# Resampled squared MLP, convolution and two-way selective scan over images

A Trainium2 kernel in Tile, and a series of changes to it. Each change is traced through the code, then its result is given.

`front` normalises an image, widens it to 100 by 100, applies a squared layer, narrows it again and convolves it into `xs` and `z` in DRAM; `scan` runs the recurrence in 8 steps of 6 blocks of 4 units per image; `finish` normalises, gates and projects the result. While `scan` runs, `front` of the next image and then `finish` of the previous one are generators stepped in three slots per unit, each yield's kind (plain, `LIGHT`, `VEC`, `FILL`, `WAIT`) saying which slot may resume it. A third generator, `all_work`, prepares `delta` and `dtu` for coming blocks through `task`. In `scan` the matmuls accumulate in PSUM tiles with tags `bank`, `g` and `y`, `decay` fills the PSUM tags `da0` and `da1`, and `piece` hands out work buffers, either `b2` tiles or one of eight slices of a tile `wide`. Tile orders the accesses by the order in which the code issues them, and, while `beating` is set, stores given to `later` are issued only when `send` takes them from `put_off`.

## The inputs

The reference program's inputs, by name, type and shape:

~~~text
x: float32 [16, 64, 64, 96]
L0_conv_W1: float32 [384, 96]
L0_conv_b1: float32 [384]
L0_conv_W2: float32 [96, 384]
L0_conv_b2: float32 [96]
L0_conv_coef: float32 [384, 3]
L1_conv_in_proj_w: float32 [384, 96]
L1_conv_conv_w: float32 [192, 1, 3, 3]
L1_conv_conv_b: float32 [192]
L1_conv_x_proj_weight: float32 [4, 38, 192]
L1_conv_dt_projs_weight: float32 [4, 192, 6]
L1_conv_dt_projs_bias: float32 [4, 192]
L1_conv_A_logs: float32 [768, 16]
L1_conv_Ds: float32 [768]
L1_conv_out_norm_w: float32 [192]
L1_conv_out_norm_b: float32 [192]
L1_conv_out_proj_w: float32 [96, 192]
~~~

## The kernel

This version passes the check below. Parts that the changes do not touch are left out, as marked.

~~~python
from contextlib import ExitStack
import numpy as np
import concourse.bass as bass
import concourse.tile as tile
from concourse import mybir
from concourse._compat import with_exitstack
F32 = mybir.dt.float32
AF = mybir.ActivationFunctionType
ALU = mybir.AluOpType
AX = mybir.AxisListType
PSUM = bass.MemoryType.PSUM
C = 96
HW = 64
L = HW * HW
UPS = 100
PP = 25
PG = 5
HB = 3
DI = 2 * C
NS = 16
ND = 4
RANK = 6
T = 1024
NT = L // T
NQ = 4
QT = T // NQ
TB = 512
GEPS = 1e-5
NEPS = 1e-5
BOTH = "natural_log_exp_and_others"
WAIT = -1
VEC = -2
LIGHT = -3
FILL = -4
# ... lines 35 to 39 left out
):
    nc = tc.nc
    B = x.shape[0]
    const = ctx.enter_context(tc.tile_pool(name="const", bufs=1))
    dram = ctx.enter_context(tc.tile_pool(name="dram", bufs=2, space=bass.MemoryType.DRAM))
    dimg = ctx.enter_context(tc.tile_pool(name="dimg", bufs=3, space=bass.MemoryType.DRAM))
    def load(src, name):
        t = const.tile(list(src.shape), F32, name=name)
        nc.sync.dma_start(out=t, in_=src)
        return t
# ... lines 50 to 62 left out
    zwt_s = const.tile([C, DI], F32, name="zwt_s")
    nc.sync.dma_start(out=zwt_s, in_=inpt[:, DI:2 * DI])
    half_s = const.tile([128, 128], F32, name="half_s")
    nc.vector.tensor_scalar(half_s, ident_s, 0.5, None, ALU.mult)
    nc.vector.tensor_scalar(dtw_s, dtw_s, 0.5, None, ALU.mult)
    one_s = const.tile([128, 1], F32, name="one_s")
    nc.gpsimd.memset(one_s, 1.0)
    eps_g = const.tile([128, 1], F32, name="eps_g")
    nc.gpsimd.memset(eps_g, GEPS)
    eps_n = const.tile([128, 1], F32, name="eps_n")
    nc.gpsimd.memset(eps_n, NEPS)
    mean_s = const.tile([128, C], F32, name="mean_s")
    nc.gpsimd.memset(mean_s, 1.0 / DI)
    w2c_s = const.tile([128, HB, C], F32, name="w2c_s")
    mt_s = const.tile([C, C], F32, name="mt_s")
    cb_s = const.tile([C, 1], F32, name="cb_s")
    wtap_s = const.tile([C, 9, DI], F32, name="wtap_s")
    pd_s = const.tile([128, 2, DI], F32, name="pd_s")
    ow_s = const.tile([128, 2, C], F32, name="ow_s")
    ob_s = const.tile([128, 2, C], F32, name="ob_s")
    ro_s = const.tile([128, C], F32, name="ro_s")
    with tc.tile_pool(name="setup", bufs=1) as sp, tc.tile_pool(name="setup_ps", bufs=1, space=PSUM) as spp:
        w1_r = sp.tile([128, HB, C], F32, name="w1_r")
        nc.sync.dma_start(out=w1_r, in_=w1)
        w2_r = sp.tile([128, HB, C], F32, name="w2_r")
        nc.sync.dma_start(out=w2_r, in_=w2t)
        cf = sp.tile([128, HB, 3], F32, name="cf")
        nc.sync.dma_start(out=cf, in_=coef)
        b2_r = sp.tile([C, 1], F32, name="b2_r")
        nc.sync.dma_start(out=b2_r, in_=b2)
        w2c1 = sp.tile([128, HB, C], F32, name="w2c1")
        cv = sp.tile([128, HB], F32, name="cv")
# ... lines 95 to 100 left out
        m_ps = spp.tile([C, C], F32, name="m_ps")
# ... lines 102 to 104 left out
        cb_ps = spp.tile([C, 1], F32, name="cb_ps")
# ... lines 106 to 108 left out
        inx = sp.tile([C, DI], F32, name="inx")
        nc.sync.dma_start(out=inx, in_=inpt[:, 0:DI])
        cw = sp.tile([C, 9, DI], F32, name="cw")
# ... lines 112 to 116 left out
        dsk_r = sp.tile([128, 2, ND], F32, name="dsk_r")
        nc.sync.dma_start(out=dsk_r, in_=dsk)
        dsum = sp.tile([128, 2], F32, name="dsum")
        nc.vector.tensor_reduce(dsum, dsk_r, AX.X, ALU.add)
        nc.vector.memset(dsum[0:64, 1:2], 1.0)
        on_r = sp.tile([128, 2, 2], F32, name="on_r")
        nc.sync.dma_start(out=on_r[:, :, 0], in_=onw)
        nc.sync.dma_start(out=on_r[:, :, 1], in_=onb)
        op_r = sp.tile([128, 2, C], F32, name="op_r")
# ... lines 126 to 135 left out
    b16 = ctx.enter_context(tc.tile_pool(name="b16", bufs=1))
    b18 = ctx.enter_context(tc.tile_pool(name="b18", bufs=1))
    b16b = ctx.enter_context(tc.tile_pool(name="b16b", bufs=1))
    b2p = ctx.enter_context(tc.tile_pool(name="b2", bufs=4))
    small = ctx.enter_context(tc.tile_pool(name="small", bufs=1))
    lin = const.tile([C, C], F32, name="lin")
    banks = []
    put_off, beating = [], []
    def later(*args, **kwargs):
        if beating:
            put_off.append((args, kwargs))
        else:
            nc.sync.dma_start(*args, **kwargs)
    def send(kept=0):
        while len(put_off) > kept:
            args, kwargs = put_off.pop(0)
            nc.sync.dma_start(*args, **kwargs)
    def bank(shape, name):
        return banks[-1].tile(shape, F32, name=name, tag="bank")
    ring, taken, fixed = [], [0], ("y0", "u0", "yu", "z0", "zx", "rx", "sq0", "o")
    def piece(shape, name):
        if not ring or name in ("t2", "sd", "sq1", "yz"):
            return b2p.tile(shape, F32, name=name, tag="piece")
        if name in fixed:
            at = fixed.index(name)
        else:
            at = taken[0] % len(ring)
            taken[0] += 1
        t = ring[at][0:shape[0], 0:int(np.prod(shape[1:]))]
        return t if len(shape) == 2 else t.rearrange("p (a b) -> p a b", b=shape[2])
    def widen_ring(pool, tag):
        wide = pool.tile([128, 8, TB], F32, name="wide", tag=tag)
        ring[:] = [wide[:, i, :] for i in range(8)]
    ycol0 = {}
    def fetch_ycol0(mi, k):
        if mi not in ycol0:
            ycol0[mi] = b16b.tile([128, L], F32, name="ycol0", tag="b16b")
        cols = slice(TB * k, TB * k + TB)
        nc.sync.dma_start(out=ycol0[mi][:, cols], in_=image[mi]["y"][1, 0:128, cols])
    def parts(out, in_, n=4, start=nc.sync.dma_start):
        step = L // n
        for i in range(n):
            start(out=out[:, step * i:step * i + step], in_=in_[:, step * i:step * i + step])
    def norm(xt, s=None):
        if s is None:
            s = small.tile([C, 8], F32, name="gs")
            for t in range(8):
                junk = piece([C, TB], "junk")
                nc.scalar.activation(junk, xt[:, TB * t:TB * t + TB], AF.Identity, accum_out=s[:, t:t + 1])
                if t < 7:
                    yield LIGHT
        m_ps = bank([C, 8], "m_ps")
        nc.tensor.matmul(m_ps, lhsT=gmask_s, rhs=s, start=True, stop=True)
        yield
        junk8 = small.tile([C, 8], F32, name="junk8")
        nmean = small.tile([C, 1], F32, name="nmean")
        nc.scalar.activation(junk8, m_ps, AF.Identity, scale=-1.0, accum_out=nmean)
        s2 = small.tile([C, 8], F32, name="gs2")
        for t in range(8):
            junk = piece([C, TB], "junk")
            nc.scalar.activation(
                junk, xt[:, TB * t:TB * t + TB], AF.Square, bias=nmean, accum_out=s2[:, t:t + 1]
            )
            if t < 7:
                yield LIGHT
        v_ps = bank([C, 8], "v_ps")
        nc.tensor.matmul(v_ps, lhsT=gmask_s, rhs=s2, start=True, stop=True)
        yield
        var = small.tile([C, 1], F32, name="var")
        nc.scalar.activation(junk8, v_ps, AF.Identity, accum_out=var)
        rg = small.tile([C, 1], F32, name="rg")
        nc.scalar.activation(var, var, AF.Ln, bias=eps_g[0:C])
        nc.scalar.activation(rg, var, AF.Exp, scale=-0.5)
        nb = small.tile([C, 1], F32, name="nb")
        nc.scalar.activation(nb, nmean, AF.Identity, scale=rg)
        return rg, nb
    def front(mi):
        x_h = x[mi]
        widen_ring(b16b, "b16b")
        made = image[mi] = {
            "xs": dimg.tile([3, 128, L], F32, name="xs_d"),
            "z": dimg.tile([DI, L], F32, name="z_d"),
            "x1": dimg.tile([C, L], F32, name="x1_d"),
        }
        xt = b16.tile([C, L], F32, name="xt", tag="b16")
# ... lines 221 to 230 left out
        def fetch_x(cg):
            xr = []
            for i in range(2):
                t = piece([128, 8, HW], "xr")
                for a in range(2):
                    c0 = 48 * a + 16 * cg + 8 * i
                    nc.sync.dma_start(out=t[64 * a:64 * a + 64], in_=x_h[:, c0:c0 + 8, :])
                xr.append(t)
            return xr
        asked = [fetch_x(0), fetch_x(1)]
        yield VEC
        shift = small.tile([C, 1], F32, name="shift")
        nc.vector.tensor_add(shift, k_ps, cb_s)
        nc.vector.tensor_add(lin, lin_ps, ident_s[0:C, 0:C])
        s_d = dram.tile([UPS, HW, C], F32, name="s_d")
        def widen(t1, g):
            ps = bank([C, PG, UPS], "xu_ps")
            for p in range(PG):
                nc.tensor.matmul(
                    ps[:, p, :], lhsT=t1[:, PG * g + p, :], rhs=up_s[0:HW, :], start=True, stop=True
                )
            return ps
        def normed(ps):
            xu = piece([C, PG, UPS], "xu")
            nc.scalar.activation(xu, ps, AF.Identity, scale=rg, bias=nb)
            return xu
        t2 = []
        def narrow():
            d_ps = bank([128, PG * C], "d_ps")
            for a in range(2):
                nc.tensor.matmul(
                    d_ps[64 * a:64 * a + 64], lhsT=down_s, rhs=t2[a].rearrange("q p c -> q (p c)"),
                    start=True, stop=True, skip_group_check=True,
                )
            t2.clear()
            return d_ps
        def stow(sd, row):
            for a in range(2):
                later(
                    out=s_d[row + PG * a:row + PG * a + PG].rearrange("p j c -> j p c"),
                    in_=sd[64 * a:64 * a + 64].rearrange("j (p c) -> j p c", c=C),
                )
        def keep_o(o_ps):
            t2.append(piece([UPS, PG, C], "t2"))
            nc.scalar.copy(t2[-1], o_ps)
# ... lines 276 to 291 left out
        for p0 in range(0, UPS, PP):
            t1 = b18.tile([HW, PP, C], F32, name="t1", tag="b18")
# ... lines 294 to 311 left out
            for g in range(PP // PG):
# ... lines 313 to 315 left out
                def grow(j):
                    h_ps.append(bank([128, PG * UPS], "h_ps"))
                    nc.tensor.matmul(
                        h_ps[j], lhsT=w1t_s[:, 128 * j:128 * (j + 1)],
                        rhs=xu.rearrange("c p q -> c (p q)"), start=True, stop=True,
                    )
                def square(j):
                    hsq.append(piece([128, PG * UPS], "hsq"))
                    nc.scalar.activation(hsq[j], h_ps[j], AF.Square, bias=b1_s[:, j:j + 1])
                empty(p0)
# ... lines 326 to 331 left out
                if more:
                    xu_ps = widen(t1, g + 1)
                elif p0 + PP < UPS:
                    asked += [fetch_x(0), fetch_x(1)]
                yield
# ... lines 337 to 340 left out
                for p in range(PG):
                    for j in range(HB):
# ... lines 343 to 345 left out
                        )
                if len(t2) == 2:
                    rows.append(row - 2 * PG)
                    d_ps = narrow()
                yield
        empty(p0)
        rows.append(row - PG)
        d_ps = narrow()
        yield
        empty(p0)
        def fetch_s(first, n):
            t = b18.tile([UPS, n, C], F32, name="s", tag="b18")
            for k in range(0, n, 8):
                nc.sync.dma_start(out=t[:, k:k + 8, :], in_=s_d[:, first + k:first + k + 8, :])
                if k in (8, 24) and k + 8 < n:
                    yield
            return t, first
        JS = 40
        yield
        send()
        s, s_first = yield from fetch_s(0, JS)
        x1 = xt
        x1v = x1.rearrange("c (h w) -> c h w", w=HW)
        sums = small.tile([C, 8], F32, name="gs")
        done = {}
        def put(j0):
            nc.scalar.activation(
                x1v[:, :, j0:j0 + 8], done.pop(j0).rearrange("c w h -> c h w"), AF.Identity, bias=shift,
                accum_out=sums[:, j0 // 8:j0 // 8 + 1],
            )
        for j0 in range(0, HW, 8):
            if j0 - 16 in done:
                put(j0 - 16)
            if j0 == JS:
                s, s_first = yield from fetch_s(JS, HW - JS)
                yield
            done[j0] = bank([C, 8, HW], "e_ps")
            nc.tensor.matmul(
                done[j0].rearrange("c w h -> c h w"), lhsT=lin, rhs=x1v[:, :, j0:j0 + 8], start=True, stop=False,
                skip_group_check=True,
            )
            for j in range(8):
                nc.tensor.matmul(
                    done[j0][:, j, :], lhsT=s[:, j0 + j - s_first, :], rhs=down_s, start=False, stop=True,
                    skip_group_check=True,
                )
            if j0 < HW - 8:
                yield LIGHT
            else:
                yield
        put(HW - 16)
        yield LIGHT
        put(HW - 8)
        def hand_on(k):
            cols = slice(L // 4 * k, L // 4 * (k + 1))
            later(out=made["x1"][:, cols], in_=x1[:, cols])
        hand_on(0)
        hand_on(1)
        rg, nb = yield from norm(x1, sums)
        xgp = b18.tile([C, HW + 2, HW + 2], F32, name="xgp", tag="b18")
        for edge in (xgp[:, 0, :], xgp[:, HW + 1, :], xgp[:, 1:HW + 1, 0], xgp[:, 1:HW + 1, HW + 1]):
            nc.vector.memset(edge, 0.0)
        for t in range(8):
# ... lines 409 to 412 left out
            if t in (0, 2):
                hand_on(2 + t // 2)
            yield LIGHT
        ring.clear()
        for i, n, tiles, both in ((1, 64, 4, 4), (0, 128, 8, 0)):
            col = b16.tile([128, tiles * TB], F32, name="col", tag="b16")
            halves = [(n * k, t0) for k, t0 in enumerate((0, both)[:128 // n])]
            turned = None
            def turn(t, row, z):
                nc.scalar.copy(
                    col.rearrange("c (w h) -> c w h", w=HW)[:, :, 8 * t:8 * t + 8],
                    row.rearrange("c (h w) -> c w h", w=HW),
                )
                for p, t0 in halves:
                    cols = slice(TB * (t + t0), TB * (t + t0) + TB)
                    nc.sync.dma_start(out=made["xs"][2 * i, 0:n, cols], in_=row[p:p + n])
                    nc.sync.dma_start(out=made["z"][128 * i:128 * i + n, cols], in_=z[p:p + n])
            for t in range(tiles):
                c_ps = bank([128, 8, HW], "c_ps")
                if turned is not None:
                    turn(*turned)
                for tap in range(9):
# ... lines 435 to 471 left out
    def finish(mi):
        y_d, xs_d, z_d, x1_d = (image[mi][k] for k in ("y", "xs", "z", "x1"))
        send()
        widen_ring(b18, "b18")
        if mi not in ycol0:
            for k in range(8):
                fetch_ycol0(mi, k)
        ycol = [ycol0.pop(mi), b16.tile([64, L], F32, name="ycol1", tag="b16")]
# ... lines 480 to 484 left out
        def fetch_y(t):
            cols = slice(TB * t, TB * t + TB)
            y0, u0, yu = piece([128, TB], "y0"), piece([128, TB], "u0"), piece([128, TB], "yu")
            nc.sync.dma_start(out=y0, in_=y_d[0, 0:128, cols])
            nc.sync.dma_start(out=u0, in_=xs_d[0, :, cols])
            nc.sync.dma_start(out=yu[0:64], in_=y_d[0, 128:DI, cols])
            nc.sync.dma_start(out=yu[64:128], in_=xs_d[2, 0:64, cols])
            return y0, u0, yu
        def centre(t, ob, n):
            oc = slice(128 * ob, 128 * ob + n)
            y_ps = bank([n, 8, HW], "yc")
            y0, u0, yu = into
            for i, (w, of) in enumerate(((pmat_s[:, 0, oc], y0), (pd_s[:, 0, oc], u0), (pd_s[:, 1, oc], yu))):
                nc.tensor.matmul(
                    y_ps, lhsT=w, rhs=of.rearrange("c (h w) -> c h w", w=HW), start=(i == 0), stop=False
                )
            for i in range(2):
                nc.tensor.matmul(
                    y_ps.rearrange("c h w -> c w h"), lhsT=pmat_s[0:128 if i == 0 else 64, i, oc],
                    rhs=ycol[i].rearrange("c (w h) -> c w h", h=HW)[:, :, 8 * t:8 * t + 8],
                    start=False, stop=(i == 1),
                )
            return y_ps.rearrange("c h w -> c (h w)")
        def squared(yc, n):
            sq = piece([128, TB], "sq0" if n == 128 else "sq1")
            nc.scalar.activation(sq[0:n], yc, AF.Square)
            return sq
        def scaled(yc, z, n):
            yz = piece([n, TB], "yz")
            nc.vector.tensor_mul(yz, yc, z)
            return yz
        def rooted(o_ps, r, z0, zx, rx):
            nc.vector.tensor_mul(rx[0:C], o_ps, r)
            e_ps = bank([C, TB], "oe_ps")
            for i, (w, of) in enumerate(((ob_s[:, 0, :], z0), (ob_s[:, 1, :], zx), (ro_s, rx))):
                nc.tensor.matmul(e_ps, lhsT=w, rhs=of, start=(i == 0), stop=(i == 2))
            return e_ps
        def fetch_z(t):
            cols = slice(TB * t, TB * t + TB)
            z0, zx, rx = piece([128, TB], "z0"), piece([128, TB], "zx"), piece([128, TB], "rx")
            nc.sync.dma_start(out=z0, in_=z_d[0:128, cols])
            nc.sync.dma_start(out=zx[0:64], in_=z_d[128:DI, cols])
            nc.sync.dma_start(out=zx[64:128], in_=x1_d[0:64, cols])
            nc.sync.dma_start(out=rx[C:128], in_=x1_d[64:C, cols])
            return z0, zx, rx
        into, left, e_ps = fetch_y(0), None, None
        for _ in range(2):
            yield
        for t in range(9):
            if left is not None:
                yield FILL
                e_ps = rooted(*left)
                yield
            if t < 8:
                yc0 = centre(t, 0, 128)
            yield
            if t < 8:
                z0, zx, rx = fetch_z(t)
            if e_ps is not None:
                o = piece([C, TB], "o")
                nc.scalar.copy(o, e_ps)
                later(out=out[mi, :, TB * t - TB:TB * t], in_=o)
            if t == 8:
                break
            if t % 2 == 0:
                yield
            sq0 = squared(yc0, 128)
            yc1 = centre(t, 1, 64)
            yield FILL
            yz0 = scaled(yc0, z0, 128)
            yield
            sq1 = squared(yc1, 64)
            v_ps = bank([C, TB], "v_ps")
            nc.tensor.matmul(v_ps, lhsT=mean_s, rhs=sq0, start=True, stop=False)
            nc.tensor.matmul(v_ps, lhsT=mean_s[0:64], rhs=sq1[0:64], start=False, stop=True)
            if t < 7:
                into = fetch_y(t + 1)
            yield FILL
            yz1 = scaled(yc1, zx[0:64], 64)
            yield
            r = sq0[0:C]
            nc.scalar.activation(r, v_ps, AF.Ln, bias=eps_n[0:C])
            nc.scalar.activation(r, r, AF.Exp, scale=-0.5)
            o_ps = bank([C, TB], "o_ps")
            for i, (yz, n) in enumerate(((yz0, 128), (yz1, 64))):
                nc.tensor.matmul(o_ps, lhsT=ow_s[0:n, i, :], rhs=yz, start=(i == 0), stop=(i == 1))
            left = o_ps, r, z0, zx, rx
    blocks = [(0, 0, 0), (0, 2, 0), (2, 0, 0), (2, 2, 1), (1, 0, 1), (1, 2, 1)]
    once = [(0, lc) for lc in range(NT)] + [(1, lc) for lc in range(NT - 1, -1, -1)]
    steps = [(mi,) + st for mi in range(B) for st in once]
    image = {}
    def scan():
        with ExitStack() as es:
            pj = es.enter_context(tc.tile_pool(name="sc_pj", bufs=1))
            up_ = es.enter_context(tc.tile_pool(name="sc_u", bufs=4))
            prp = es.enter_context(tc.tile_pool(name="sc_pr", bufs=2))
            cp = es.enter_context(tc.tile_pool(name="sc_bc", bufs=5))
            p3 = es.enter_context(tc.tile_pool(name="sc_3", bufs=4))
            p4 = es.enter_context(tc.tile_pool(name="sc_4", bufs=4))
            po = es.enter_context(tc.tile_pool(name="sc_o", bufs=2))
            p2 = es.enter_context(tc.tile_pool(name="sc_2", bufs=2))
            yp = es.enter_context(tc.tile_pool(name="sc_y", bufs=1))
            stp = es.enter_context(tc.tile_pool(name="sc_st", bufs=2))
            dctx = es.enter_context(tc.tile_pool(name="dctx", bufs=3, space=bass.MemoryType.DRAM))
            tasks = [(v, t) for v in (0, 2, 1) for t in (0, TB)]
            def open_step(st):
                ctxs[st].update(
                    rows=dctx.tile([2, 2 * NS, T], F32, name="rows"),
                    delta=[dctx.tile([128, T], F32, name=f"delta_d{v}") for v in range(3)],
                    dtu=[dctx.tile([128, T], F32, name=f"dtu_d{v}") for v in range(3)],
                    pr={},
                )
            def fetch_u(st, v, t):
                mi, _, lc = steps[st]
                uv = up_.tile([128, TB], F32, name="u")
                nc.sync.dma_start(out=uv, in_=image[mi]["xs"][v, :, lc * T + t:lc * T + t + TB])
                return uv
            def mix(st, us, ps):
                pair = steps[st][1]
                pp = ps.tile([128, TB], F32, name="pp", tag="g")
                for v in range(3):
                    nc.tensor.matmul(pp, lhsT=xpt_s[:, pair, v, :], rhs=us[v], start=(v == 0), stop=(v == 2))
                return pp
            def mixed(st, t, pp):
                pr = prp.tile([128, TB], F32, name="pr")
                nc.scalar.activation(pr, pp, AF.Identity, bias=bumps_s)
                for r in range(2):
                    later(
                        out=ctxs[st]["rows"][r, :, t:t + TB], in_=pr[64 * r:64 * r + 2 * NS, :]
                    )
                ctxs[st]["pr"][t] = pr
            def task(st, k, ps, make, late=False):
# ... lines 617 to 619 left out
                s = ps.tile([128, TB], F32, name="s", tag="g")
                nc.tensor.matmul(
                    s, lhsT=dtw_s[:, pair, v, :], rhs=ctx["pr"][t], start=True, stop=False, skip_group_check=True
                )
                yield
                e, d, m, w = (make(k) for k in ("e", "d", "m", "w"))
                for _ in range(1 if late else 2):
                    yield
                nc.scalar.activation(m, s, AF.Abs, scale=2.0)
                nc.scalar.activation(e, m, AF.Exp, scale=-1.0)
                for _ in range(1 if late else 2):
                    yield
                nc.scalar.activation(w, e, AF.Identity, bias=one_s)
                nc.scalar.activation(d, e, AF.Ln, bias=one_s)
                for _ in range(2 if late else 3):
                    yield
                nc.scalar.activation(w, w, AF.Identity, scale=-1.0, bias=one_s)
                for by, of in ((half_s, m), (ident_s, w), (ident_s, e), (ident_s, d)):
                    nc.tensor.matmul(s, lhsT=by, rhs=of, start=False, stop=(of is d), skip_group_check=True)
                for _ in range(3):
                    yield
# ... lines 641 to 646 left out
            def near(name):
                return pj.tile([128, TB], F32, name=name)
            def all_work(mi_of):
                chain = [(st + (k > 5), k % 6) for st in range(len(steps)) for k in (3, 4, 5, 6, 7, 8)]
                current = task(*chain[0], gps, near)
                next(current)
                pp = waiting = None
                for b in range(len(chain)):
                    mine, bi = divmod(b, len(blocks))
                    more = mine + 1 < len(steps)
                    for p in range(3 * NQ):
                        if pp is not None and p == 1:
                            mixed(*pp)
                            pp = None
                        elif p == 2 and waiting is not None:
                            current, waiting = waiting, None
                        if current is not None:
                            next(current, None)
                        if more and bi in (2, 3):
                            if p == 3:
                                if bi == 2:
# ... lines 668 to 671 left out
                                us = [fetch_u(mine + 1, v, TB * (bi - 2)) for v in range(3)]
                            elif p == 11:
                                pp = mine + 1, TB * (bi - 2), mix(mine + 1, us, gps)
                        if p == 11:
                            current = None
                            if b + 1 < len(chain) and chain[b + 1][0] < len(steps):
                                if pp is not None:
                                    waiting = task(*chain[b + 1], gps, near, True)
                                else:
                                    current = task(*chain[b + 1], gps, near)
                                    next(current)
                        yield
            def spread(out, what, ctx, bi, e):
                v, s0, r = blocks[bi]
                nc.sync.dma_start(
                    out=out,
                    in_=ctx[what][v][32 * (s0 + e):32 * (s0 + e) + 32, :].unsqueeze(1).to_broadcast([32, NQ, T]),
                )
            def fetch_dtu(ctx, bi):
                t = p2.tile([128, 2, T], F32, name="dtu")
                for e in range(2):
                    spread(t[:, e, :], "dtu", ctx, bi, e)
                return t
            def fetch_delta(ctx, bi, e):
                t = p3.tile([128, T], F32, name="delta")
                spread(t, "delta", ctx, bi, e)
                return t
            def fetch_bc(ctx, r, j, what):
                t = cp.tile([128, T], F32, name="bt" if what == 0 else "ct")
                first = NS * what + NQ * j
                nc.sync.dma_start(
                    out=t, in_=ctx["rows"][r, first:first + NQ, :].unsqueeze(0).to_broadcast([32, NQ, T])
                )
                return t
            ypart = {}
            def fetch_y0(lc, bi):
                y0 = yp.tile([128, 2 * QT], F32, name="y0")
                nc.sync.dma_start(out=y0, in_=ypart[lc, bi])
                return y0
# ... lines 711 to 715 left out
            far_w = b18.tile([128, 6, TB], F32, name="far_w", tag="b18")
            far = {k: far_w[:, i, :] for i, k in enumerate(("e", "d", "m", "w", "dtu", "delta"))}
            def begin(t, ps):
                us = [fetch_u(0, v, t) for v in range(3)]
                yield
                pp = mix(0, us, ps)
                yield
                mixed(0, t, pp)
                yield
                yield from task(0, t // TB, ps, far.get if t else near)
                if t == 0:
                    yield from task(0, 2, ps, near)
            open_step(0)
            with tc.tile_pool(name="side_ps", bufs=4, space=PSUM) as side:
# ... lines 730 to 741 left out
            banks.append(es.enter_context(tc.tile_pool(name="b_ps", bufs=2, space=PSUM)))
            aps = es.enter_context(tc.tile_pool(name="sc_aps", bufs=1, space=PSUM))
            yps = es.enter_context(tc.tile_pool(name="sc_yps", bufs=1, space=PSUM))
            gps = es.enter_context(tc.tile_pool(name="sc_gps", bufs=1, space=PSUM))
            y0s, states, ys = {}, [None] * len(blocks), {}
            def group(n, e):
                st, bi, _ = units[n]
                v, s0, r = blocks[bi]
                return 2 * steps[st][1] + r, s0 + e if v < 2 else 4 + e
            das, bs, odds = {}, {}, {}
            def decay(n, e):
                k, g = group(n, e)
                da = aps.tile([128, T], F32, name="da", tag=f"da{e}")
                nc.scalar.activation(da, deltas[n // NQ, e], AF.Exp, scale=a_s[:, k, g, units[n][2]:units[n][2] + 1])
                das[n, e] = da
            def drive(n):
                b = p4.tile([128, 2, T], F32, name="b")
                bt = bc[0, blocks[units[n][1]][2], units[n][2]]
                nc.gpsimd.tensor_mul(b, dtus[n // NQ], bt.unsqueeze(1).to_broadcast([128, 2, T]))
                bs[n] = b
            def recur(n, e, out):
                st, bi, j = units[n]
                pair = steps[st][1]
                da, b = das.pop((n, e)), bs[n][:, e, :]
                before = 0.0 if st % NT == 0 else states[bi][0][:, e, j:j + 1]
                if pair == 0:
                    nc.vector.tensor_tensor_scan(out, da, b, before, ALU.mult, ALU.add)
                else:
                    nc.vector.tensor_tensor_scan(out[:, ::-1], da[:, ::-1], b[:, ::-1], before, ALU.mult, ALU.add)
            def keep(n, e, h, copy):
                st, bi, j = units[n]
                if st % NT < NT - 1:
                    end = h[:, T - 1:T] if steps[st][1] == 0 else h[:, 0:1]
                    copy(states[bi][1][:, e, j:j + 1], end)
            def read_out(n):
                st, bi, j = units[n]
                _, pair, lc = steps[st]
                if j == 0:
                    ys[n // NQ] = yps.tile([128, 2, QT], F32, name="y")
                y = ys[n // NQ]
                if j == 0 and pair == 1:
                    nc.tensor.matmul(
                        y.rearrange("p e t -> p (e t)"), lhsT=ident_s, rhs=y0s.pop((lc, bi)), start=True,
                        stop=False, skip_group_check=True,
                    )
                b = bs.pop(n)
                weighed = b[:, 0, :], odds.pop(n, b[:, 1, :])
                for e in range(2):
                    for q in range(NQ):
                        nc.tensor.matmul(
                            y[32 * q:32 * q + 32, e, :], lhsT=fold_s, rhs=weighed[e][:, QT * q:QT * q + QT],
                            start=(pair == 0 and j == 0 and e == 0), stop=(j == NQ - 1), skip_group_check=True,
                        )
            def store(n):
# ... lines 796 to 798 left out
                yt = yp.tile([128, 2, QT], F32, name="yt")
                nc.scalar.copy(yt, ys.pop(n // NQ))
                yield
                if pair == 0:
                    part = dram.tile([128, 2 * QT], F32, name="part", tag=f"part{lc}_{bi}")
                    ypart[lc, bi] = part
                    nc.sync.dma_start(out=part, in_=yt.rearrange("p e t -> p (e t)"))
                else:
                    g = s0 if v < 2 else 4
                    for q in range(NQ):
                        first = T * lc + QT * q
                        nc.sync.dma_start(
                            out=image[mi]["y"][r, 32 * g:32 * g + 64, first:first + QT].rearrange(
                                "(e c) t -> c e t", e=2
                            ),
                            in_=yt[32 * q:32 * q + 32, :, :],
                        )
            class Background:
                def __init__(self, gen):
                    self.gen, self.said, self.n = gen, None, 0
                def step(self):
                    self.said = next(self.gen, 0)
                    self.n += 1
                    if self.said == 0:
                        self.gen = None
                def at(self, position):
                    if self.gen is None:
                        return
                    if position == 2:
                        if self.said == LIGHT:
                            self.step()
                        if self.gen is not None and self.said not in (VEC, FILL) and (self.said != WAIT or j == NQ - 2):
                            self.step()
                    elif self.said == (VEC, FILL)[position] or (self.said == LIGHT and position == 1 and j >= 2):
                        self.step()
                def drain(self):
                    while self.gen is not None:
                        self.step()
            ahead_gen = behind_gen = Background(None)
            work = None
            def slot(position):
                back = ahead_gen if ahead_gen.gen is not None else behind_gen
                next(work, None)
                back.at(position)
                if back is ahead_gen and back.gen is None and position == 2:
                    behind_gen.at(position)
            last = len(units) - 1
            work = all_work(lambda: mi)
            for n in range(2):
                drive(n)
            for e in range(2):
                decay(0, e)
            storing = None
            beating.append(True)
            for n, (st, bi, j) in enumerate(units):
                mi, pair, lc = steps[st]
                v, s0, r = blocks[bi]
                m = n // NQ
                if n % per_image == 0:
                    image[mi]["y"] = dram.tile([2, DI, L], F32, name="y_d")
                    behind_gen.drain()
                    send()
                    ahead_gen = behind_gen = Background(None)
                    if mi + 1 < B:
                        ahead_gen = Background(front(mi + 1))
                elif n % per_image == 2 and mi > 0:
                    behind_gen = Background(finish(mi - 1))
                if j == 0:
                    new = stp.tile([128, 2, NQ], F32, name="new", tag=f"st{bi}")
                    states[bi] = (states[bi][1] if states[bi] else None, new)
                if j == 0:
                    ahead = None
                    if bi + 1 < len(blocks):
                        ahead = ctxs[st], bi + 1
                    elif n + NQ <= last:
                        ahead = ctxs[st + 1], 0
                    if ahead:
                        dtus[m + 1] = fetch_dtu(*ahead)
                odd_here = j == NQ - 1
                h = das[n, 1] if odd_here else bs[n][:, 1, :]
                recur(n, 1, h)
                if not odd_here:
                    decay(n + 1, 1)
                slot(0)
                if storing is not None:
                    next(storing, 0)
                    storing = None
                if not odd_here:
                    odds[n] = po.tile([128, T], F32, name="odd")
# ... lines 888 to 892 left out
                if odd_here:
                    nc.vector.tensor_mul(bs[n][:, 1, :], states_of_odd, bc[1, r, j])
                    keep(n, 1, states_of_odd, nc.scalar.copy)
                    if n < last:
                        decay(n + 1, 1)
                else:
                    keep(n, 1, states_of_odd, nc.vector.tensor_copy)
                if n >= 1 and j == 0:
                    storing = store(n - 1)
                    next(storing)
# ... lines 903 to 907 left out
                read_out(n)
                due = list(put_off)
                slot(2)
                for one in due:
                    if put_off and put_off[0] is one:
                        send(len(put_off) - 1)
                if j < 2 and ahead:
                    deltas[m + 1, 1 - j] = fetch_delta(*ahead, 1 - j)
                if j == 1 and n + 3 <= last and steps[units[n + 3][0]][1] == 1:
                    st2, bi2, _ = units[n + 3]
                    y0s[steps[st2][2], bi2] = fetch_y0(steps[st2][2], bi2)
                at = n % per_step
                for what in range(2):
                    ahead_j = at - (2 * NQ - 1 + what)
                    if 0 <= ahead_j < NQ:
                        bc[what, 1, ahead_j] = fetch_bc(ctxs[st], 1, ahead_j, what)
                    ahead_j = at - (5 * NQ - 1 + what)
                    if 0 <= ahead_j < NQ and st + 1 < len(steps):
                        bc[what, 0, ahead_j] = fetch_bc(ctxs[st + 1], 0, ahead_j, what)
            send()
            beating.clear()
            for _ in store(last):
                pass
            behind_gen.drain()
            banks.pop()
    with tc.manual_schedule():
        with tc.tile_pool(name="first_ps", bufs=8, space=PSUM) as pool:
            banks.append(pool)
            for _ in front(0):
                pass
            banks.pop()
        scan()
        with tc.tile_pool(name="last_ps", bufs=8, space=PSUM) as pool:
            banks.append(pool)
            for _ in finish(B - 1):
                pass
            banks.pop()
def _rows(edge):
    p, j = np.arange(UPS)[:, None], np.arange(HW)[None, :]
    k = np.arange(1, HW // 2 + 1)
    weight = np.where(k == HW // 2, edge, 1.0)
    at = (p * HW - j * UPS) % (UPS * HW)
    return 1.0 + 2.0 * np.cos(2 * np.pi * ((at[:, :, None] * k) % (UPS * HW)) / (UPS * HW)) @ weight
def _constants():
    up = _rows(1.0) / HW
# ... lines 953 to 967 left out
def _blocks(a):
    return np.stack([a[0:128], np.concatenate([a[128:], a[128:]])], axis=1)
# ... lines 970 to 1006 left out
def kernel(**inputs):
# ... lines 1008 to 1010 left out
    B = arrays["x"].shape[0]
    nc = bacc.Bacc("TRN2", target_bir_lowering=False, num_devices=1, dynamic_dma_scratch_size=1024)
    args = {
        k: nc.dram_tensor(f"in_{k}", a.shape, mybir.dt.from_np(a.dtype), kind="ExternalInput").ap()
        for k, a in arrays.items()
    }
    args["out"] = nc.dram_tensor("out_0", (B, C, L), F32, kind="ExternalOutput").ap()
# ... lines 1018 to 1023 left out
~~~

## The check

Each version is built for the chip and then run in the instruction-level simulator with its race detector on. The run must end, and the outputs must be finite and agree with the reference within bounds. A version can fail by a data race (a PSUM bank conflict among them), a semaphore race, a deadlock, NaN or inf, wrong values, a read of memory that it has not written, or a refusal by the build. The simulator fills memory that was never written with NaN and refuses most reads of bytes that still belong to an earlier tile. Tile gives a tile its slot at its first write; tiles of one tag take their slots in the order in which the code first writes them, while other ready work may be reordered; a deadlock over slots is found when the kernel is built.

## Change 1, to the kernel above

~~~diff
--- before.py
+++ after.py
@@ -357,13 +357,14 @@
             t = b18.tile([UPS, n, C], F32, name="s", tag="b18")
             for k in range(0, n, 8):
                 nc.sync.dma_start(out=t[:, k:k + 8, :], in_=s_d[:, first + k:first + k + 8, :])
-                if k in (8, 24) and k + 8 < n:
+                if k == 16 and k + 8 < n:
                     yield
             return t, first
         JS = 40
         yield
         send()
         s, s_first = yield from fetch_s(0, JS)
+        yield
         x1 = xt
         x1v = x1.rearrange("c (h w) -> c h w", w=HW)
         sums = small.tile([C, 8], F32, name="gs")
@@ -378,7 +379,8 @@
                 put(j0 - 16)
             if j0 == JS:
                 s, s_first = yield from fetch_s(JS, HW - JS)
-                yield
+                for _ in range(2):
+                    yield
             done[j0] = bank([C, 8, HW], "e_ps")
             nc.tensor.matmul(
                 done[j0].rearrange("c w h -> c h w"), lhsT=lin, rhs=x1v[:, :, j0:j0 + 8], start=True, stop=False,
@@ -389,13 +391,10 @@
                     done[j0][:, j, :], lhsT=s[:, j0 + j - s_first, :], rhs=down_s, start=False, stop=True,
                     skip_group_check=True,
                 )
-            if j0 < HW - 8:
-                yield LIGHT
-            else:
-                yield
-        put(HW - 16)
-        yield LIGHT
-        put(HW - 8)
+            yield LIGHT
+        yield
+        for j0 in sorted(done):
+            put(j0)
         def hand_on(k):
             cols = slice(L // 4 * k, L // 4 * (k + 1))
             later(out=made["x1"][:, cols], in_=x1[:, cols])
@@ -506,7 +505,7 @@
                 )
             return y_ps.rearrange("c h w -> c (h w)")
         def squared(yc, n):
-            sq = piece([128, TB], "sq0" if n == 128 else "sq1")
+            sq = piece([128, TB], "sq")
             nc.scalar.activation(sq[0:n], yc, AF.Square)
             return sq
         def scaled(yc, z, n):
@@ -528,8 +527,7 @@
             nc.sync.dma_start(out=rx[C:128], in_=x1_d[64:C, cols])
             return z0, zx, rx
         into, left, e_ps = fetch_y(0), None, None
-        for _ in range(2):
-            yield
+        yield
         for t in range(9):
             if left is not None:
                 yield FILL
@@ -537,9 +535,8 @@
                 yield
             if t < 8:
                 yc0 = centre(t, 0, 128)
+                z0, zx, rx = fetch_z(t)
             yield
-            if t < 8:
-                z0, zx, rx = fetch_z(t)
             if e_ps is not None:
                 o = piece([C, TB], "o")
                 nc.scalar.copy(o, e_ps)
@@ -623,15 +620,15 @@
                 )
                 yield
                 e, d, m, w = (make(k) for k in ("e", "d", "m", "w"))
-                for _ in range(1 if late else 2):
+                for _ in range(0 if late else 2):
                     yield
                 nc.scalar.activation(m, s, AF.Abs, scale=2.0)
                 nc.scalar.activation(e, m, AF.Exp, scale=-1.0)
-                for _ in range(1 if late else 2):
+                for _ in range(2):
                     yield
                 nc.scalar.activation(w, e, AF.Identity, bias=one_s)
                 nc.scalar.activation(d, e, AF.Ln, bias=one_s)
-                for _ in range(2 if late else 3):
+                for _ in range(3):
                     yield
                 nc.scalar.activation(w, w, AF.Identity, scale=-1.0, bias=one_s)
                 for by, of in ((half_s, m), (ident_s, w), (ident_s, e), (ident_s, d)):
@@ -655,10 +652,10 @@
                     mine, bi = divmod(b, len(blocks))
                     more = mine + 1 < len(steps)
                     for p in range(3 * NQ):
-                        if pp is not None and p == 1:
+                        if pp is not None and p == 0:
                             mixed(*pp)
                             pp = None
-                        elif p == 2 and waiting is not None:
+                        elif p == 1 and waiting is not None:
                             current, waiting = waiting, None
                         if current is not None:
                             next(current, None)
@@ -813,14 +810,16 @@
                             ),
                             in_=yt[32 * q:32 * q + 32, :, :],
                         )
+            DR=[]
             class Background:
                 def __init__(self, gen):
                     self.gen, self.said, self.n = gen, None, 0
                 def step(self):
                     self.said = next(self.gen, 0)
                     self.n += 1
+                    if DR: print("@drainstep", self.n, flush=True)
                     if self.said == 0:
-                        self.gen = None
+                        self.gen = None; print('@end', n % per_image, self.n, flush=True)
                 def at(self, position):
                     if self.gen is None:
                         return
@@ -838,8 +837,12 @@
             work = None
             def slot(position):
                 back = ahead_gen if ahead_gen.gen is not None else behind_gen
+                last_place = j == NQ - 1 and position == 2
+                if last_place:
+                    back.at(position)
                 next(work, None)
-                back.at(position)
+                if not last_place:
+                    back.at(position)
                 if back is ahead_gen and back.gen is None and position == 2:
                     behind_gen.at(position)
             last = len(units) - 1
@@ -856,7 +859,9 @@
                 m = n // NQ
                 if n % per_image == 0:
                     image[mi]["y"] = dram.tile([2, DI, L], F32, name="y_d")
+                    DR.append(1)
                     behind_gen.drain()
+                    DR.clear()
                     send()
                     ahead_gen = behind_gen = Background(None)
                     if mi + 1 < B:
@@ -874,6 +879,8 @@
                         ahead = ctxs[st + 1], 0
                     if ahead:
                         dtus[m + 1] = fetch_dtu(*ahead)
+                elif j < 3 and ahead:
+                    deltas[m + 1, 2 - j] = fetch_delta(*ahead, 2 - j)
                 odd_here = j == NQ - 1
                 h = das[n, 1] if odd_here else bs[n][:, 1, :]
                 recur(n, 1, h)
@@ -911,8 +918,6 @@
                 for one in due:
                     if put_off and put_off[0] is one:
                         send(len(put_off) - 1)
-                if j < 2 and ahead:
-                    deltas[m + 1, 1 - j] = fetch_delta(*ahead, 1 - j)
                 if j == 1 and n + 3 <= last and steps[units[n + 3][0]][1] == 1:
                     st2, bi2, _ = units[n + 3]
                     y0s[steps[st2][2], bi2] = fetch_y0(steps[st2][2], bi2)
~~~

The change re-times the yields of `front`, `finish` and `task`, moves the `fetch_z` and `fetch_delta` calls, swaps the order inside `slot` at a block's end, adds debug prints, and names both squares `sq`. Two things are to be checked: whether the `ring` place each `sq` piece receives holds nothing still to be read, and whether a late `task` queues its `dtu` stores early enough for `fetch_dtu`.

`squared` asks for `piece([128, TB], "sq")`. The name is neither in `("t2", "sd", "sq1", "yz")` nor in `fixed`, so its place is `taken[0] % len(ring)`, one of eight. Those places also serve `y0`, `u0`, `yu`, `z0`, `zx`, `rx` as 0 to 5 and `o` as 7. In the loop of `finish` only the squares draw from `taken`, two per `t`, so over eight trips `sq0` walks either the even or the odd places.

On the even walk `sq0` gets place 4, on the odd walk place 3. `fetch_z(t)` has already filled both, and `squared(yc0, 128)` overwrites `zx` or `z0` before `scaled` and `rooted` read it. All are slices of one tile `wide`, so the accesses are ordered and nothing races; the product simply uses a square.

A late `task` starts at `p == 1` with 1 + 0 + 2 + 3 + 3 = 9 printed yields, against `p == 2` and 8 in the kernel above. Both continue at `p == 10`, so `fetch_dtu` is served equally. The output is wrong through `sq` alone.

Verdict: it gives wrong values.

Result: the version gave wrong values.

~~~text
output 0 (16, 64, 64, 96): relative error 7.327e-01 (under 2e-2 is asked for); farthest at (15, 17, 0, 19): 11.004109382629395 for -2.798424243927002
~~~

## Change 2, to the kernel above

~~~diff
--- before.py
+++ after.py
@@ -357,7 +357,7 @@
             t = b18.tile([UPS, n, C], F32, name="s", tag="b18")
             for k in range(0, n, 8):
                 nc.sync.dma_start(out=t[:, k:k + 8, :], in_=s_d[:, first + k:first + k + 8, :])
-                if k in (8, 24) and k + 8 < n:
+                if k == 16 and k + 8 < n:
                     yield
             return t, first
         JS = 40
@@ -378,7 +378,8 @@
                 put(j0 - 16)
             if j0 == JS:
                 s, s_first = yield from fetch_s(JS, HW - JS)
-                yield
+                for _ in range(2):
+                    yield
             done[j0] = bank([C, 8, HW], "e_ps")
             nc.tensor.matmul(
                 done[j0].rearrange("c w h -> c h w"), lhsT=lin, rhs=x1v[:, :, j0:j0 + 8], start=True, stop=False,
@@ -389,13 +390,10 @@
                     done[j0][:, j, :], lhsT=s[:, j0 + j - s_first, :], rhs=down_s, start=False, stop=True,
                     skip_group_check=True,
                 )
-            if j0 < HW - 8:
-                yield LIGHT
-            else:
-                yield
-        put(HW - 16)
-        yield LIGHT
-        put(HW - 8)
+            yield LIGHT
+        yield
+        for j0 in sorted(done):
+            put(j0)
         def hand_on(k):
             cols = slice(L // 4 * k, L // 4 * (k + 1))
             later(out=made["x1"][:, cols], in_=x1[:, cols])
@@ -528,8 +526,7 @@
             nc.sync.dma_start(out=rx[C:128], in_=x1_d[64:C, cols])
             return z0, zx, rx
         into, left, e_ps = fetch_y(0), None, None
-        for _ in range(2):
-            yield
+        yield
         for t in range(9):
             if left is not None:
                 yield FILL
@@ -537,9 +534,8 @@
                 yield
             if t < 8:
                 yc0 = centre(t, 0, 128)
+                z0, zx, rx = fetch_z(t)
             yield
-            if t < 8:
-                z0, zx, rx = fetch_z(t)
             if e_ps is not None:
                 o = piece([C, TB], "o")
                 nc.scalar.copy(o, e_ps)
@@ -623,15 +619,15 @@
                 )
                 yield
                 e, d, m, w = (make(k) for k in ("e", "d", "m", "w"))
-                for _ in range(1 if late else 2):
+                for _ in range(0 if late else 2):
                     yield
                 nc.scalar.activation(m, s, AF.Abs, scale=2.0)
                 nc.scalar.activation(e, m, AF.Exp, scale=-1.0)
-                for _ in range(1 if late else 2):
+                for _ in range(2):
                     yield
                 nc.scalar.activation(w, e, AF.Identity, bias=one_s)
                 nc.scalar.activation(d, e, AF.Ln, bias=one_s)
-                for _ in range(2 if late else 3):
+                for _ in range(3):
                     yield
                 nc.scalar.activation(w, w, AF.Identity, scale=-1.0, bias=one_s)
                 for by, of in ((half_s, m), (ident_s, w), (ident_s, e), (ident_s, d)):
@@ -655,10 +651,10 @@
                     mine, bi = divmod(b, len(blocks))
                     more = mine + 1 < len(steps)
                     for p in range(3 * NQ):
-                        if pp is not None and p == 1:
+                        if pp is not None and p == 0:
                             mixed(*pp)
                             pp = None
-                        elif p == 2 and waiting is not None:
+                        elif p == 1 and waiting is not None:
                             current, waiting = waiting, None
                         if current is not None:
                             next(current, None)
@@ -838,8 +834,12 @@
             work = None
             def slot(position):
                 back = ahead_gen if ahead_gen.gen is not None else behind_gen
+                last_place = j == NQ - 1 and position == 2
+                if last_place:
+                    back.at(position)
                 next(work, None)
-                back.at(position)
+                if not last_place:
+                    back.at(position)
                 if back is ahead_gen and back.gen is None and position == 2:
                     behind_gen.at(position)
             last = len(units) - 1
@@ -874,6 +874,8 @@
                         ahead = ctxs[st + 1], 0
                     if ahead:
                         dtus[m + 1] = fetch_dtu(*ahead)
+                elif j < 3 and ahead:
+                    deltas[m + 1, 2 - j] = fetch_delta(*ahead, 2 - j)
                 odd_here = j == NQ - 1
                 h = das[n, 1] if odd_here else bs[n][:, 1, :]
                 recur(n, 1, h)
@@ -911,8 +913,6 @@
                 for one in due:
                     if put_off and put_off[0] is one:
                         send(len(put_off) - 1)
-                if j < 2 and ahead:
-                    deltas[m + 1, 1 - j] = fetch_delta(*ahead, 1 - j)
                 if j == 1 and n + 3 <= last and steps[units[n + 3][0]][1] == 1:
                     st2, bi2, _ = units[n + 3]
                     y0s[steps[st2][2], bi2] = fetch_y0(steps[st2][2], bi2)
~~~

The change re-times the yields of `front`, `finish` and `task`, runs `mixed` and the waiting task one slot earlier, moves the `fetch_z` and `fetch_delta` calls, and reorders `slot` at a block's last position. Two things are to be checked: whether a late `task` still has its `dtu` stores sent before `fetch_dtu` reads them, and whether `fetch_z` refills `z0`, `zx` and `rx` only after `rooted` has read them.

A late `task` leaves `waiting` at `p == 1`, one slot after `mixed` has made `ctx["pr"][t]`. Its printed yields are 1 + 0 + 2 + 3 + 3 = 9, so resumption ten, the one past them all, falls at `p == 10`. The kernel above starts at `p == 2` with 1 + 1 + 1 + 2 + 3 = 8, and resumption nine also falls at `p == 10`. The rest of `task` therefore keeps slots 10 and 11, before `current = None` and before `fetch_dtu` at the next `j == 0`. The swap in `slot` reorders slot 11 internally and moves nothing into the next block.

`fixed` gives `z0`, `zx` and `rx` places 3, 4 and 5 in every trip. In trip `t`, `rooted(*left)` with the previous trip's pieces stands above `yc0 = centre(t, 0, 128)`, and `fetch_z(t)` stands below it. The previous `scaled` calls are earlier still. All three pieces are slices of `wide`, so Tile holds the new DMAs until those reads are done. At `t == 8` the guard `if t < 8` skips the fetch.

Verdict: it passes the check.

Result: the version passed the check.

## Change 3, on top of change 2

~~~diff
--- before.py
+++ after.py
@@ -364,6 +364,7 @@
         yield
         send()
         s, s_first = yield from fetch_s(0, JS)
+        yield
         x1 = xt
         x1v = x1.rearrange("c (h w) -> c h w", w=HW)
         sums = small.tile([C, 8], F32, name="gs")
@@ -834,12 +835,8 @@
             work = None
             def slot(position):
                 back = ahead_gen if ahead_gen.gen is not None else behind_gen
-                last_place = j == NQ - 1 and position == 2
-                if last_place:
-                    back.at(position)
                 next(work, None)
-                if not last_place:
-                    back.at(position)
+                back.at(position)
                 if back is ahead_gen and back.gen is None and position == 2:
                     behind_gen.at(position)
             last = len(units) - 1
~~~

The change adds a yield after the first `fetch_s` and makes `slot` always step `work` before the background generator, dropping the `last_place` exception. Two things are to be checked: whether `front` has written the next image's `xs` before `fetch_u` reads it, and whether the work issued at a block's last slot shares no PSUM tile or `put_off` order with the background step that now follows it.

From the yield before `send()` up to `norm`, `front` pauses three times plain, five `LIGHT`, two plain, three `LIGHT`, one plain. The kernel above has the same six and eight with the last pair exchanged, and its `finish` has one yield more. There `finish(mi - 1)` starts only after `front` ends and passes at most one plain yield per unit, 36 before the `o` copy at `t == 7`. Two `o` copies inside `drain()` would meet unsent in `ring` place 7, so that passing kernel ends `front` before unit 158 of 192. The next image's `fetch_u` first comes at unit 177, and one exchanged pair stays well inside that gap.

At `p == 11` the work writes `pp` or `s`, tag `g` of `sc_gps`. The background writes tag `bank` of `b_ps`, another pool. `due = list(put_off)` is taken before `slot(2)`, so what either queues there waits for a later send, in either order. Each entry carries its own `out` and `in_`, and its producer is issued before it.

Verdict: it passes the check.

Result: the version passed the check.

## Change 4, on top of change 2

~~~diff
--- before.py
+++ after.py
@@ -364,6 +364,7 @@
         yield
         send()
         s, s_first = yield from fetch_s(0, JS)
+        yield
         x1 = xt
         x1v = x1.rearrange("c (h w) -> c h w", w=HW)
         sums = small.tile([C, 8], F32, name="gs")
~~~

The change adds one plain yield in `front` between the first `fetch_s` and the matmuls that use `s`. Two things are to be checked: whether `front`, one step longer, still writes all of the next image's `xs` before `fetch_u` reads it and before its generator is replaced, and whether `s` keeps its `b18` slot until its last matmul has read it.

From the yield before `send()` up to `norm`, `front` pauses three times plain, five `LIGHT`, two plain, three `LIGHT`, one plain. The kernel above has the same six and eight with the last pair exchanged, and its `finish` has one yield more. There `finish(mi - 1)` follows `front` and passes at most one plain yield per unit, 36 before the `o` copy at `t == 7`. Two `o` copies inside `drain()` would meet unsent in `ring` place 7, so that passing kernel ends `front` before unit 158. `fetch_u` turns to the next image at unit 177 and the generator is replaced at 192; one exchanged pair stays well inside that.

`s` holds the single `b18` slot. All five chunks of `fetch_s(0, JS)` are issued before the new yield, and the groups `j0` = 0 to 32 read columns 0 to 39 after it. No unit of `scan` writes a `b18` tile meanwhile, and `finish` cannot start before `front` ends. The second `fetch_s` stands at `j0 == JS`, behind the fifth group, so its first write waits only for work already issued.

Verdict: it passes the check.

Result: the version passed the check.
